# A change to a kernel

A Trainium2 kernel in raw Bass. Each change is traced through the code before it is run; then its result is given, and at the end why.

## The inputs

From the reference program:

~~~python
kernel_name = 'mk_vit_tower_d2_tok_img256_r4_3d72ec'
~~~

The reference program's inputs, by name, type and shape:

~~~text
x: float32 [64, 1, 64, 64]
L0_tok_W: float32 [64, 64]
L0_tok_b: float32 [64]
L0_attn_w_qkv: float32 [64, 192]
L0_attn_b_qkv: float32 [192]
L0_attn_w_proj: float32 [64, 64]
L0_attn_b_proj: float32 [64]
L0_attn_rel_pos_bias: float32 [8, 127]
L0_ffn_W_gat: float32 [64, 16]
L0_ffn_att_src: float32 [4, 4]
L0_ffn_att_dst: float32 [4, 4]
L0_ffn_b_gat: float32 [16]
L0_ffn_ln_gamma: float32 [16]
L0_ffn_ln_beta: float32 [16]
L0_ffn_W1: float32 [4, 64, 128]
L0_ffn_b1: float32 [4, 128]
L0_ffn_W2: float32 [4, 128, 64]
L0_ffn_b2: float32 [4, 64]
L0_ffn_edge_index: int32 [2, 262144]
L1_attn_Wq: float32 [64, 64]
L1_attn_bq: float32 [64]
L1_attn_Wk: float32 [64, 64]
L1_attn_bk: float32 [64]
L1_attn_Wv: float32 [64, 64]
L1_attn_bv: float32 [64]
L1_attn_Wl: float32 [64, 64]
L1_attn_bl: float32 [64]
L1_attn_gamma: float32 [64]
L1_attn_beta: float32 [64]
L1_ffn_gamma: float32 [64]
L1_ffn_beta: float32 [64]
L1_ffn_Wr: float32 [64, 8]
L1_ffn_br: float32 [8]
L1_ffn_W1: float32 [8, 64, 128]
L1_ffn_b1: float32 [8, 128]
L1_ffn_W2: float32 [8, 128, 64]
L1_ffn_b2: float32 [8, 64]
~~~

## The kernel

This version passes the check below. Parts that the changes do not touch are left out, as marked.

~~~python
import itertools
import math
from contextlib import ExitStack
import concourse.bass as bass
from concourse import mybir
F32 = mybir.dt.float32
BF16 = mybir.dt.bfloat16
F16 = mybir.dt.float16
I32 = mybir.dt.int32
ALU = mybir.AluOpType
ACT = mybir.ActivationFunctionType
AX = mybir.AxisListType
P = 128
D = 64
IMG = 64
WIN = 64
M = IMG * WIN
TILES = M // P
HD = 8
NH = D // HD
# ... lines 21 to 24 left out
EC = EDGES // P
EPS = 1e-5
GCH = 8
CCH = 24
# ... lines 29 to 45 left out
    first, last = GCH * j, GCH * j + GCH
# ... lines 47 to 65 left out
def bc(ap, n):
    return ap.unsqueeze(len(ap.shape)).broadcast_to([*ap.shape, n])
def bc_at(ap, axis, n):
    a = ap.unsqueeze(axis)
    return a.broadcast_to([*a.shape[:axis], n, *a.shape[axis + 1:]])
def equal(eng, out, index, values):
    pairs, n = out.shape[1], out.shape[2]
    return eng.tensor_tensor(out, bc_at(index[:, 0:n], 1, pairs),
                             bc_at(values.rearrange("p (c x) -> p c x", x=2), 2, n), ALU.is_equal)
def weighted_by(eng, out, onehot, values):
    return eng.tensor_tensor(out, onehot, bc_at(values.rearrange("p (c x) -> p c x", x=2), 2, out.shape[2]), ALU.mult)
class Memory:
    def __init__(self, nc, ctx):
        self.nc, self.ctx = nc, ctx
    def sb(self, name, shape, dt=F32):
        return self.ctx.enter_context(self.nc.sbuf_tensor(name, shape, dt))
    def ps(self, name, shape, dt=F32):
        return self.ctx.enter_context(self.nc.psum_tensor(name, shape, dt))
    def sem(self, name):
        return self.ctx.enter_context(self.nc.semaphore(name))
class Stage:
    cooling = []
    def __init__(self, mem):
        self.nc, self.ctx, self.signals = mem.nc, ExitStack(), []
        m = Memory(mem.nc, self.ctx)
        self.sb, self.ps = m.sb, m.ps
    def sem(self, name):
        self.signals.append(self.nc.alloc_semaphore(name=name))
        return self.signals[-1]
# ... lines 95 to 109 left out
def allocate_constants(mem, a, k):
# ... lines 111 to 114 left out
    k.relbias = mem.sb("relbias", [P, NH, WIN])
# ... lines 116 to 133 left out
    k.headmask = mem.sb("headmask", [P, 2, NH])
# ... lines 135 to 152 left out
    for x in range(2):
        half = slice(x * D, (x + 1) * D)
        loads += [
            (k.b2_cols[half, :], a["L1_ffn_b2"].rearrange("e d -> d e")),
            (k.affine[half, 0:1], a["L1_ffn_gamma"].rearrange("(p a) -> p a", a=1)),
            (k.affine[half, 1:2], a["L1_ffn_beta"].rearrange("(p a) -> p a", a=1)),
            (k.wr[half, :], a["L1_ffn_Wr"]),
            (k.w1[1][half], a["L1_ffn_W1"].rearrange("e d h -> d e h")),
# ... lines 161 to 175 left out
def tokenize(nc, mem, a, k, h, xT_all, edges, lists, loads):
# ... lines 177 to 181 left out
    pT = [mem.ps(f"patchT_ps{b}", [D, 8, P]) for b in range(2)]
    ph = [mem.ps(f"token_ps{b}", [P, 8, D]) for b in range(2)]
    weight_rows, weight_ps = mem.sb("wtok_rows", [D, D]), mem.ps("wtok_ps", [D, D])
    bias_rows, bias_ps = mem.sb("bias_rows", [WIN, NH, WIN]), mem.ps("bias_ps", [P, NH, WIN])
    reverse = mem.sb("reverse", [WIN, 2, WIN])
    loaded = [mem.sem(f"images_loaded{c}") for c in range(n)]
    weight_loaded, bias_loaded, constants_loaded = (
        mem.sem(f"{x}_loaded") for x in ("wtok", "window_bias", "constants"))
    filled, padded, xT_padded, selected, masked, picked, ones = (
        mem.sem(x) for x in ("constants_filled", "weights_padded", "xT_padded", "constants_selected",
                             "headmask_made", "pick_made", "patch_ones"))
    weight_turned, weight_ready, bias_turned, folds = (
        mem.sem(x) for x in ("wtok_turned", "wtok_ready", "window_bias_turned", "folds_made"))
    cut, turned, copied, mapped, saved = (
        mem.sem(f"patch_{x}") for x in ("cut", "turned", "copied", "mapped", "saved"))
    with nc.Block() as block:
        @block.sync
        def _(sp):
# ... lines 200 to 205 left out
            sp.dma_start(bias_rows[:], bass.AP(a["L0_attn_rel_pos_bias"].tensor, 0,
                                               [[1, WIN], [2 * WIN - 1, NH], [1, WIN]])).then_inc(bias_loaded, 16)
# ... lines 208 to 213 left out
        def _(pool):
            fills = ((k.ident, 0.0), (reverse, 0.0), (k.eps, EPS), (k.headmask, 1.0), (k.lower, 1.0),
# ... lines 216 to 223 left out
            pool.affine_select(reverse[:], reverse[:], [[0, 2], [1, WIN]], ALU.not_equal, 1.0,
                               base=1 - WIN, channel_multiplier=1).then_inc(selected, 1)
            pool.affine_select(k.headmask[:], k.headmask[:], [[-D, 2], [-HD, NH]], ALU.is_ge, 0.0,
# ... lines 227 to 234 left out
            pool.affine_select(k.headmask[:], k.headmask[:], [[D, 2], [HD, NH]], ALU.is_ge, 0.0,
                               base=HD - 1, channel_multiplier=-1).then_inc(masked, 1)
# ... lines 237 to 247 left out
        def _(pe):
# ... lines 249 to 251 left out
            for c in range(n):
# ... lines 253 to 262 left out
                elif c == 0:
                    pe.wait_ge(ones, 2)
# ... lines 265 to 273 left out
        def _(act):
# ... lines 275 to 281 left out
            act.activation(k.relbias[:], bias_ps[:], ACT.Copy)
        @block.vector
        def _(dve):
# ... lines 285 to 293 left out
            for b in range(2):
                dve.memset(xT[b][D:D + 1, :], 1.0).then_inc(ones, 1)
# ... lines 296 to 309 left out
            dve.tensor_copy(k.pick[:].rearrange("r p t (x m) -> r (p t x) m", x=2),
                            bc(k.pick_small[:].rearrange("r p t x -> r (p t x)"), D))
            dve.wait_ge(masked, 1)
            dve.tensor_tensor(k.headmask[:, 0, :], k.headmask[:, 0, :], k.headmask[:, 1, :], ALU.add)
def normalize(nc, mem, k, h, xn, xT, call, projections, weight=None, out=None, affine=None,
# ... lines 315 to 320 left out
    with nc.Block() as block:
        @block.vector
        def _(dve):
            def center(g):
                part = slice(8 * g, 8 * g + 8)
# ... lines 326 to 329 left out
                dve.tensor_tensor(xc[:, part, :], h[:, part, :], bc(s[:, 1, part], D), ALU.subtract)\
                    .then_inc(centered, 1)
            def square_sum(g):
                part = slice(8 * g, 8 * g + 8)
                dve.wait_ge(squared, groups + g + 1)
                dve.tensor_reduce(s[:, 2, part], sq[:, part, :], AX.X, ALU.add).then_inc(summed, 1)
            def invert(g):
                part = slice(8 * g, 8 * g + 8)
                dve.wait_ge(rooted, groups + g + 1)
                dve.reciprocal(s[:, 4, part], s[:, 3, part]).then_inc(inverted, 1)
            def save(c):
# ... lines 341 to 343 left out
                else:
                    dve.tensor_tensor(out[:, 4 * c:4 * c + 4, :].rearrange("p (t a) n -> p a t n", a=2),
                                      pj[c % 2][:, :, 0:2 * N].rearrange("p a (t n) -> p a t n", n=N),
                                      bc_at(bc_at(offset[:], 1, 2), 1, 2), ALU.add).then_inc(saved, 1)
# ... lines 348 to 360 left out
        def _(pool):
            for c in range(n):
                pool.wait_ge(inverted, groups + c // 2 + 1)
                if c > 1:
                    pool.wait_ge(turned, chunks + c - 1)
                part = slice(4 * c, 4 * c + 4)
                pool.tensor_tensor(xs[c % 2][:], xc[:, part, :], bc(s[:, 4, part], D), ALU.mult)\
                    .then_inc(scaled, 1)
        @block.scalar
        def _(act):
            def evacuate(c):
                act.wait_ge(turned, chunks + c + 1)
                x = xT[0:D, c * 512:(c + 1) * 512] if halves is None else halves[:, c * 256:(c + 1) * 256]
                if affine is None:
                    ins = act.activation(x, pT[c % 2][:], ACT.Copy)
                else:
                    ins = act.activation(x, pT[c % 2][:], ACT.Identity, bias=affine[:, 1:2], scale=affine[:, 0:1])
                ins.then_inc(evacuated, 1)
            for g in range(G + 3):
                if g < G:
                    part = slice(8 * g, 8 * g + 8)
                    act.wait_ge(centered, groups + g + 1)
                    act.activation(sq[:, part, :], xc[:, part, :], ACT.Square).then_inc(squared, 1)
                if 0 < g <= G:
                    part = slice(8 * g - 8, 8 * g)
                    act.wait_ge(summed, groups + g)
                    act.activation(s[:, 3, part], s[:, 2, part], ACT.Sqrt, bias=k.eps[:, 0:1], scale=1.0 / D)\
                       .then_inc(rooted, 1)
                if g > 2:
                    evacuate(2 * g - 6)
                    evacuate(2 * g - 5)
        @block.tensor
        def _(pe):
            def project(c):
                pe.wait_ge(evacuated, chunks + c + 1)
                if c > 1:
                    pe.wait_ge(saved, projected + c - 1)
                for t in range(4):
                    if halves is None:
                        tile = slice((4 * c + t) * P, (4 * c + t + 1) * P)
                        ins = pe.matmul(pj[c % 2][:, t, 0:N], xT[:, tile], weight)
                    else:
                        half, x = slice(t % 2 * D, (t % 2 + 1) * D), t // 2
                        ins = pe.matmul(pj[c % 2][:, t % 2, x * N:(x + 1) * N],
                                        halves[half, (2 * c + x) * P:(2 * c + x + 1) * P], weight[half])
                ins.then_inc(mapped, 1)
            for c in range(n):
                pe.wait_ge(scaled, chunks + c + 1)
                if c > 1:
                    pe.wait_ge(evacuated, chunks + c - 1)
                for t in range(4 if halves is None else 2):
                    rows = xs[c % 2][:, t, :] if halves is None else \
                        xs[c % 2][:, 2 * t:2 * t + 2, :].rearrange("p t d -> p (t d)")
                    ins = pe.transpose(pT[c % 2][:, t * P:(t + 1) * P], rows, k.ident[:])
                ins.then_inc(turned, 1)
                if N and c > 0:
                    project(c - 1)
            if N:
# ... lines 419 to 425 stand in the diff
    prT = [mem.sb(f"wa_probsT{b}", [P, NH // 2, P]) for b in range(2)]
    mx = [mem.sb(f"wa_max{b}", [P, NH]) for b in range(2)]
    rs = [mem.sb(f"wa_rsum{b}", [P, NH]) for b in range(2)]
    o = [mem.sb(f"wa_o{b}", [P, D]) for b in range(2)]
    oT = [mem.sb(f"wa_oT{b}", [D + 1, P]) for b in range(2)]
    qkv_ps = [mem.ps("wa_qkv_ps", [P, 512])] * 2
    edges.stage(mem)
    s_ps = [mem.ps(f"wa_s_ps{b}", [P, NH, WIN]) for b in range(2)]
    t_ps = [mem.ps(f"wa_t_ps{b}", [P, NH // 2, P]) for b in range(2)]
# ... lines 435 to 444 stand in the diff
        @block.sync
        def _(sp):
            edges.store_lo(sp)
        @block.gpsimd
        def _(pool):
            def keys(c, b, first):
# ... lines 451 to 458 stand in the diff
                for b in range(2):
                    keys(2 * i + b, b, False)
        @block.tensor
        def _(pe):
            def qkv(c, b, first):
                if c:
                    pe.wait_ge(qk_ready, c)
                    pe.wait_ge(vbd_ready, c)
                pe.sem_inc(k.pe_passed, 1)
                for r in range(2):
                    half = xT[:, c * P + r * WIN:c * P + (r + 1) * WIN]
                    for j in range(2):
                        pe.matmul(qkv_ps[b][r * D:(r + 1) * D, j * WIN:(j + 1) * WIN],
                                  k.wqkv[:, j * D:(j + 1) * D], half)
                for r in range(2):
                    window = xT[:, c * P + r * WIN:c * P + (r + 1) * WIN]
                    for t in range(2):
                        out = qkv_ps[b][t * WIN:(t + 1) * WIN, 2 * D + r * (D // 2):2 * D + (r + 1) * (D // 2)]
                        ins = pe.matmul(out.rearrange("s (g d) -> s g d", d=HD), window,
                                        k.wqkv[:, 2 * D:3 * D].rearrange("k (g t d) -> k t g d", t=2, d=HD)[:, t])
                ins.then_inc(qkv_done, 1)
            def scores(c, b, first):
                pe.wait_ge(qk_ready, c + 1)
                pe.wait_ge(kbd_ready, c + 1)
# ... lines 483 to 491 stand in the diff
                if not first:
                    pe.wait_ge(probsT_ready, c - 1)
                for g in range(NH // 2):
                    ins = pe.transpose(t_ps[b][:, g, :], pr[b][:, 2 * g:2 * g + 2, :], k.ident[:])
                ins.then_inc(probs_turned, 1)
            def values(c, b, first):
                pe.wait_ge(probsT_ready, c + 1)
                pe.wait_ge(vbd_ready, c + 1)
                if not first:
                    pe.wait_ge(added, c - 1)
                for r in range(2):
                    for g in range(NH // 2):
                        ins = pe.matmul(o_ps[b][r * WIN:(r + 1) * WIN, OW * g:OW * (g + 1)],
                                        prT[b][:, g, r * WIN:(r + 1) * WIN], vbd[b][:, r, g])
                ins.then_inc(o_done, 1)
            def turn_out(c, b):
                pe.wait_ge(o_scaled, c + 1)
                pe.sem_inc(k.pe_passed, 1)
                pe.transpose(o_ps[b][0:D, 128:256], o[b][:], k.ident[:]).then_inc(o_turned, 1)
            def project(c, b):
                pe.wait_ge(oT_ready, c + 1)
                pe.matmul(o_ps[b][:, 256:256 + D], oT[b][:], k.wproj[:]).then_inc(proj_done, 1)
            def step(c, b, first=False, start=False, end=False):
                turn(c, b, first)
                if not end:
                    qkv(c + 2, b, False)
                if not start:
                    turn_out(c - 1, 1 - b)
                values(c, b, first)
                if not start:
                    project(c - 1, 1 - b)
                if not end:
                    scores(c + 2, b, False)
                edges.multiply(pe, c, k)
            pe.wait_ge(ones, 6)
            qkv(0, 0, True)
            qkv(1, 1, True)
            scores(0, 0, True)
            scores(1, 1, True)
            step(0, 0, first=True, start=True)
            step(1, 1, first=True)
            for c in range(2, n - 2):
                step(c, c % 2)
            step(n - 2, 0, end=True)
            step(n - 1, 1, end=True)
            turn_out(n - 1, 1)
            project(n - 1, 1)
        @block.scalar
        def _(act):
            act.wait_ge(zeroed, 2)
            def queries(c, b, first):
                act.wait_ge(qkv_done, c + 1)
                if not first:
                    act.wait_ge(scores_done, c - 1)
                act.activation(qk[b][:].rearrange("d j s -> d (j s)"), qkv_ps[b][:, 0:2 * WIN],
                               ACT.Copy).then_inc(qk_ready, 1)
            def values(c, b, first):
                if not first:
                    act.wait_ge(o_done, c - 1)
                v = qkv_ps[b][:, 2 * D:3 * D].rearrange("s (r g d) -> s r g d", r=2, d=HD)
                for t in range(2):
                    half = slice(t * WIN, (t + 1) * WIN)
                    act.activation(vbd[b][half, :, :, t, 0:HD], v[half], ACT.Copy)\
                       .then_inc((v0_ready, vbd_ready)[t], 1)
            def probs(c, b, first):
                act.wait_ge(max_done, c + 1)
                if not first:
                    act.wait_ge(probs_turned, c - 1)
                for h in range(NH):
                    ins = act.activation(pr[b][:, h, :], sc[b][:, h, :], ACT.Exp, bias=mx[b][:, h:h + 1], scale=-1.0)
                ins.then_inc(exp_done, 1)
            def turned(c, b, first):
                act.wait_ge(probs_turned, c + 1)
                if not first:
                    act.wait_ge(o_done, c - 1)
                act.activation(prT[b][:], t_ps[b][:], ACT.Copy).then_inc(probsT_ready, 1)
            def outT(c, b):
                act.wait_ge(o_turned, c + 1)
                act.activation(oT[b][0:D, :], o_ps[b][0:D, 128:256], ACT.Copy).then_inc(oT_ready, 1)
            def step(c, b, first=False, start=False, end=False, last=False):
                turned(c, b, first)
                if not end:
                    queries(c + 2, b, False)
                if not start:
                    outT(c - 1, 1 - b)
                if not last:
                    probs(c + 1, 1 - b, start)
                if not end:
                    values(c + 2, b, False)
            for b in range(2):
                queries(b, b, True)
                values(b, b, True)
            probs(0, 0, True)
            step(0, 0, first=True, start=True)
            step(1, 1, first=True)
            with act.Fori(1, n // 2 - 1) as i:
                for b in range(2):
                    step(2 * i + b, b)
            step(n - 2, 0, end=True)
            step(n - 1, 1, end=True, last=True)
            outT(n - 1, 1)
        @block.vector
        def _(dve):
            def bias(c, b, first):
                dve.wait_ge(scores_done, c + 1)
                if not first:
                    dve.wait_ge(exp_done, c - 1)
                dve.scalar_tensor_tensor(sc[b][:], s_ps[b][:], -float(HD) ** -0.5, k.relbias[:], ALU.mult,
                                         ALU.subtract).then_inc(biased, 1)
                dve.wait_ge(biased, c + 1)
                dve.tensor_reduce(mx[b][:], sc[b][:], AX.X, ALU.min).then_inc(max_done, 1)
            def scale(c, b, first):
                dve.wait_ge(o_done, c + 1)
                out = o_ps[b][:, 0:NH * (HD + 1)].rearrange("q (h d) -> q h d", d=HD + 1)
                dve.reciprocal(rs[b][:], out[:, :, HD]).then_inc(rsum_done, 1)
                dve.wait_ge(rsum_done, c + 1)
                if not first:
                    dve.wait_ge(o_turned, c - 1)
                dve.tensor_tensor(o[b][:].rearrange("q (h d) -> q h d", d=HD), out[:, :, 0:HD],
                                  bc(rs[b][:], HD), ALU.mult).then_inc(o_scaled, 1)
            def add(c, b):
                dve.wait_ge(proj_done, c + 1)
                dve.tensor_tensor(h[:, bass.ds(c, 1), :].rearrange("p a d -> p (a d)"),
                                  h[:, bass.ds(c, 1), :].rearrange("p a d -> p (a d)"),
# ... lines 616 to 621 stand in the diff
                    dve.memset(vbd[b][x * WIN:(x + 1) * WIN, :, :, x, HD:HD + 1], 1.0).then_inc(ones, 1)
                dve.memset(oT[b][D:D + 1, :], 1.0).then_inc(ones, 1)
            for b in range(2):
                bias(b, b, True)
            for c in range(n):
                b = c % 2
                edges.now = c
                for _ in range(3):
                    next(lists, None)
                scale(c, b, c < 2)
                if c > 0:
                    add(c - 1, 1 - b)
                if c + 2 < n:
                    bias(c + 2, b, False)
            add(n - 1, 1)
class EdgeLists:
    def __init__(self, mem, nc):
        self.scratch = mem.sb("edge_scratch", [P, 3 * EC + REST])
        self.src, self.dst = (self.scratch[:, x * EC:x * EC + EC].bitcast(I32) for x in range(2))
        self.room = mem.sb("list_onehots", [P, GCH * P * RING + GCH * RCH * REACH * RING + GCH * RCH * REACH // 2
                                            + 4 * RC], BF16)
        self.keys, self.other = mem.sb("edge_keys", [P, EC]), mem.sb("edge_other", [P, EC])
        self.lasts = self.scratch[:, 2 * EC:3 * EC]
        self.rest = self.scratch[:, 3 * EC:3 * EC + REST]
        self.more, self.eight = mem.sb("edge_more", [P, XC]), mem.sb("edge_eight", [P, 8])
        self.last_found = mem.sb("last_found", [P, LC])
        self.digits = [self.scratch[:, x * LC:x * LC + LC].bitcast(I32) for x in range(2)]
        self.late_digits = [self.room[:].bitcast(F32)[:, 8192 + x * RC:8192 + x * RC + RC].bitcast(I32) for x in range(2)]
        self.last_lo, self.last_hi = mem.sb("last_dst_lo", [P, LC], BF16), mem.sb("last_dst_hi", [P, LC], BF16)
        self.counts, self.before = mem.sb("found_counts", [P, TILES]), mem.sb("found_before", [P, TILES])
        self.low, self.high = mem.sb("reach_low", [P, RC]), mem.sb("reach_high", [P, RC])
        self.lower, self.iota16 = mem.sb("lower_partitions", [P, P]), mem.sb("iota_fp16", [P, P], F16)
        self.iota_rep = mem.sb("iota_fp16_twice", [P, P, 2], F16)
        self.iota_p, self.iota_far = mem.sb("iota_partition", [P, 1]), mem.sb("iota_partition_far", [P, 1])
        self.ones = mem.sb("all_ones", [P, P])
        self.src_index, self.slot_lo = mem.sb("slot_src_index", [P, SC], I32), mem.sb("slot_dst_lo", [P, SC])
        self.near, self.far = (mem.sb(f"slot_{x}_lo", [P, RCHUNKS, SIDE], F16) for x in ("near", "far"))
        self.loT = mem.sb("slot_dst_lo_T", [P, 2, P], BF16)
        self.found = mem.sb("edge_found", [P, RC])
        self.lo_dram = nc.dram_tensor("slot_lo_dram", (SC, P), BF16, kind="Internal").ap()
        self.stat, self.top = mem.sb("edge_stat", [P, 2]), mem.sb("edge_top", [P, 2])
        self.lim = mem.sb("edge_limits", [P, 2], I32)
        self.limits = mem.sb("edge_trips", [P, 2], I32)
        (self.loaded, self.step, self.reduced, self.counted, self.found_more, self.passed, self.filled,
         self.bucketed, self.prefixed, self.move_ready, self.moved, self.decoded, self.turned, self.turned_out,
         self.lo_stored) = (mem.sem("edges_" + x) for x in (
             "loaded", "step", "rest_reduced", "rest_counted", "more_found", "vector_waits_passed", "reach_filled",
             "bucketed", "prefixed", "move_ready", "moved", "decoded", "lo_turned", "lo_turned_out", "lo_stored"))
        self.done = 0
        self.now = -1
    def load(self, sp, edges):
        edges = edges.rearrange("a (p c) -> a p c", p=P)
        sp.dma_start(self.src, edges[0]).then_inc(self.loaded, 16)
        sp.dma_start(self.dst, edges[1]).then_inc(self.loaded, 16)
    def stage(self, mem):
        self.bank = mem.ps("edge_bank", [P, 512])
# ... lines 678 to 683 left out
        row, col = GCH * P, GCH * RCH * REACH
# ... lines 685 to 693 left out
    def constants(self, pool):
        for j in range(FOUND_CHUNKS):
            low, high = reach(j)
            part = slice(GCH * j, GCH * j + GCH)
            pool.memset(self.low[:, part], float(low)).then_inc(self.filled, 1)
            pool.memset(self.high[:, part], float(high)).then_inc(self.filled, 1)
# ... lines 700 to 705 left out
        pool.memset(self.ones[:], 1.0).then_inc(self.filled, 1)
# ... lines 707 to 710 left out
        pool.tensor_copy(self.iota_rep[:], bc(self.iota16[:], 2)).then_inc(self.filled, 1)
# ... lines 712 to 723 left out
    def form(self, dve, k):
# ... lines 725 to 727 left out
        self.after(dve, dve.tensor_scalar(A, self.src, float(M - 1), 1.0, ALU.min, ALU.add))
        self.after(dve, dve.scalar_tensor_tensor(B, self.dst, float(M), A, ALU.mult, ALU.add))
        yield
        self.after(dve, dve.scalar_tensor_tensor(B, self.dst, float(M), B, ALU.is_lt, ALU.mult))
        yield
        self.after(dve, dve.scalar_tensor_tensor(L, A, float(M), B, ALU.is_equal, ALU.mult))
# ... lines 734 to 736 left out
        half, quarter = self.scratch[:, 0:EC // 2], self.scratch[:, EC // 2:EC // 4 * 3]
        self.halve(dve, A, rest[:, 1024:2048], half)
        yield
        self.halve(dve, half, rest[:, 512:1024], quarter)
        self.halve(dve, quarter, rest[:, 256:512], rest[:, 0:256])
        yield
        half = self.scratch[:, EC:EC + EC // 2]
        self.halve(dve, L, rest[:, EC + 512:EC + 1536], half)
        yield
        self.halve(dve, half, rest[:, EC:EC + 512], self.last_found[:, 0:512])
        yield
        pool = rest[:, EC + 1536:EC + 1536 + REAL_POOL]
        at = 0
# ... lines 750 to 773 left out
        for t in range(TILES):
            x, y = columns(t)
            dve.tensor_scalar(self.match[:, t, 0:y - x], bucket[:, x:y], float(t + 1), 0.0, ALU.is_equal, ALU.add,
# ... lines 777 to 812 left out
        for j in range(FOUND_CHUNKS):
# ... lines 814 to 819 left out
            part, iota = slice(GCH * j, GCH * j + GCH), self.iota_rep[:]
# ... lines 821 to 854 left out
        self.split(dve, slice(0, 512), self.digits)
# ... lines 856 to 870 left out
        self.split(dve, slice(512, LC), self.late_digits)
# ... lines 872 to 879 left out
    def multiply(self, pe, c, k):
        slots = self.bank[:, 0:2 * SC].rearrange("p (x c) -> p x c", x=2)
        if c == PREFIX_STEP:
# ... lines 883 to 885 left out
            pe.matmul(before[:, 1::2], self.ones[:], self.counts[:, 0::2], start=False, stop=True,
# ... lines 887 to 912 left out
    def find_more(self, dve):
# ... lines 914 to 916 left out
        self.after(dve, dve.tensor_scalar(lim[:, 1:2], self.top[:, 0:1], float(GX - 1), None, ALU.add))
# ... lines 918 to 931 left out
def graph_router(nc, mem, a, k, hg, edges, lists, xT, ys, gates):
# ... lines 933 to 946 left out
    step = mem.sem("nodes_step")
    src_ready, dst_ready, max_ready, top_ready, table_ready, nobody_ready = (
        mem.sem(x) for x in ("src_rows_ready", "dst_rows_ready", "src_max_ready", "src_top_ready", "dst_table_ready",
                             "nobody_ready"))
    src_stored, last_loaded, dst_stored = (
        mem.sem(x) for x in ("src_rows_stored", "last_row_loaded", "dst_rows_stored"))
    self_shift, last_shift, self_exp, last_exp = (
        mem.sem(x) for x in ("self_shifted", "last_shifted", "self_exp", "last_exp"))
    sview = srow[:, :, W:NSRC]
    dview, mview = drow[:, :, 0:GH], drow[:, :, GH:NDST]
    acc = mem.ps("edge_acc", [P, 2, 512])
# ... lines 958 to 970 left out
    wide, half = P * CCH, D * CCH
    clo = [room[:, b * wide:b * wide + half].rearrange("p (c q x) -> p c q x", c=CCH // 2, x=2) for b in range(2)]
    chi = [room[:, b * wide + half:(b + 1) * wide].rearrange("p (c q x) -> p c q x", c=CCH // 2, x=2)
# ... lines 974 to 994 left out
    both = [loop.ps(f"edge_both{b}", [P, 512]) for b in range(2)]
# ... lines 996 to 1000 left out
    h_ps = [loop.ps(f"moe0_h_ps{b}", [P, 512]) for b in range(2)]
    y_ps = [loop.ps(f"moe0_y_ps{b}", [P, 512]) for b in range(2)]
    (dst_done, dst_taken, added, leaky, shifted, exp_done, weighted, first_part, part_left, second_part, parts_ready,
     summed, taken, finished) = (mem.sem("edge_" + x) for x in (
         "dst_done", "dst_taken", "added", "leaky", "shifted", "exp_done", "weighted", "first_part", "part_left",
         "second_part", "parts_ready", "summed", "taken", "finished"))
    clo_ready, chi_ready, counted, iota_ready, count_grouped = (
        mem.sem("count_" + x) for x in ("lo_ready", "hi_ready", "used", "iota_ready", "grouped"))
    h_done, gelu_done, y_done, y_saved = (mem.sem("moe0_" + x) for x in ("h_done", "gelu_done", "y_done", "y_saved"))
    gathered = [mem.sem(f"edge_gathered{b}") for b in range(3)]
    lo_loaded, lo_matched = [mem.sem(f"edge_lo_loaded{b}") for b in range(2)], mem.sem("edge_lo_matched")
    near_matched, near_ready, far_ready = (mem.sem("edge_" + x) for x in ("near_matched", "near_ready", "far_ready"))
    (more_step, more_keyed, more_src, more_dst, more_shifted, more_exp, more_ready, more_used) = (
        mem.sem("more_" + x) for x in ("step", "keyed", "src_gathered", "dst_gathered", "shifted", "exp", "ready",
# ... lines 1015 to 1020 left out
    with nc.Block() as block:
        @block.vector
        def _(dve):
# ... lines 1024 to 1029 left out
            def chunk(c):
# ... lines 1031 to 1036 left out
                dve.tensor_tensor(ee[b][:, 0], src[:, :, W:NSRC], ad[b][:, :, 0:GH], ALU.add).then_inc(added, 1)
                dve.wait_ge(added, c + 1)
# ... lines 1039 to 1043 left out
                dve.tensor_tensor(val[b][:, :, :, 0:GE], src[:, :, 0:W].rearrange("p c (h e) -> p c h e", e=GE),
                                  bc(val[b][:, :, :, GE], GE), ALU.mult).then_inc(weighted, 1)
# ... lines 1046 to 1073 left out
            def count(c):
# ... lines 1075 to 1077 left out
                part = slice(CCH * c, CCH * c + CCH)
# ... lines 1079 to 1084 left out
            def more(i):
# ... lines 1086 to 1094 left out
                follow(dve.tensor_tensor(xolo[:], bc_at(k.iota_lo[:], 1, GX), bc(xlo[:], P), ALU.is_equal), 5)
                follow(dve.tensor_tensor(xohi[:], bc_at(k.iota_lo[:, 0:TILES], 1, GX), bc(xhi[:], TILES),
# ... lines 1097 to 1104 left out
                follow(dve.tensor_tensor(xval[:, :, :, 0:GE], xgs[:, :, 0:W].rearrange("p c (h e) -> p c h e", e=GE),
                                         bc(xval[:, :, :, GE], GE), ALU.mult), 10)
                dve.tensor_tensor(xspread, bc_at(xval[:].rearrange("p c h e -> p c (h e)"), 2, TILES),
                                  bc(xohi[:], NV), ALU.mult).then_inc(more_ready, 1)
# ... lines 1109 to 1111 left out
            after(dve.tensor_tensor(prod, hg[:], bc_at(k.att_src[:], 1, TILES), ALU.mult))
# ... lines 1113 to 1117 left out
            after(dve.tensor_tensor(prod, hg[:], bc_at(k.att_dst[:], 1, TILES), ALU.mult))
            after(dve.tensor_reduce(dview, prod.rearrange("p t (h e) -> p t h e", e=GE), AX.X, ALU.add))
            dve.wait_ge(top_ready, 1)
            after(dve.tensor_tensor(e[:, 0], dview, bc_at(top[:], 1, TILES), ALU.add))
# ... lines 1122 to 1132 left out
            dve.tensor_copy(iota_twice, bc(iota16[:], 2)).then_inc(iota_ready, 1)
# ... lines 1134 to 1138 left out
            after(dve.tensor_tensor(e[:, 1], dview, bc_at(last[:, W:NSRC], 1, TILES), ALU.add))
# ... lines 1140 to 1142 left out
            after(dve.tensor_tensor(own[:, :, :, 0:GE], hg[:].rearrange("p t (h e) -> p t h e", e=GE),
                                    bc(own[:, :, :, GE], GE), ALU.mult))
            dve.wait_ge(last_exp, 1)
            for hh in range(GH):
                after(dve.tensor_tensor(from_last[:, :, hh, 0:GE], bc_at(last[:, hh * GE:(hh + 1) * GE], 1, TILES),
                                        bc(from_last[:, :, hh, GE], GE), ALU.mult))
# ... lines 1149 to 1256 left out
        def _(pe):
            def fetch(c):
# ... lines 1259 to 1263 left out
                for j in range(RCH):
                    rows, cols = dst_ps[b][:, j].rearrange("p s f -> p (s f)"), slice(j * P, (j + 1) * P)
# ... lines 1266 to 1308 left out
            for c in range(RCHUNKS):
# ... lines 1310 to 1318 left out
                if c == MIDDLE:
                    pe.wait_ge(edges.found_more, 3)
                    trips = pe.value_load(edges.limits[0:1, 1:2], min_val=1, max_val=XC // GX)
                    with pe.Fori(0, trips) as i:
                        pe.wait_ge(more_ready, i + 1)
                        for j in range(GX):
                            rows = xspread[:, j].rearrange("p t v -> p (t v)")
                            for half in range(2):
                                ins = pe.matmul(acc[:, half, 0:HALF], xolo[:, j, :],
                                                rows[:, half * HALF:(half + 1) * HALF], start=False, stop=False,
# ... lines 1329 to 1345 left out
    centered, squared, var_ready, std_ready = (
        mem.sem(f"agg_{x}") for x in ("centered", "squared", "var_ready", "std_ready"))
    fstep = mem.sem("agg_step")
    with nc.Block() as block:
        @block.vector
        def _(dve):
# ... lines 1352 to 1359 left out
            after(dve.tensor_tensor(flat, flat, bc(counts[:], NV), ALU.mult))
# ... lines 1361 to 1363 left out
            for half in range(2):
                part = own[:, half * 16:(half + 1) * 16].rearrange("p t h e -> p (t h e)")
                after(dve.tensor_tensor(part, part, acc[:, half, 0:HALF], ALU.add))
            after(dve.tensor_scalar(rden[:], own[:, :, :, GE], 1e-16, None, ALU.add))
            after(dve.reciprocal(rden[:], rden[:]))
            after(dve.tensor_tensor(agg.rearrange("p t (h e) -> p t h e", e=GE), own[:, :, :, 0:GE],
                                    bc(rden[:], GE), ALU.mult))
            after(dve.tensor_tensor(agg, agg, bc_at(k.b_gat[:], 1, TILES), ALU.add))
            after(dve.tensor_reduce(st[:, 0], agg, AX.X, ALU.add))
            after(dve.tensor_scalar(st[:, 1], st[:, 0], 1.0 / W, None, ALU.mult))
            dve.tensor_tensor(nrm, agg, bc(st[:, 1], W), ALU.subtract).then_inc(centered, 1)
# ... lines 1375 to 1378 left out
            after(dve.tensor_tensor(agg, nrm, bc(st[:, 4], W), ALU.mult))
            after(dve.tensor_tensor(agg, agg, bc_at(k.ln_gamma[:], 1, TILES), ALU.mult))
            after(dve.tensor_tensor(agg, agg, bc_at(k.ln_beta[:], 1, TILES), ALU.add))
# ... lines 1382 to 1390 left out
    with nc.Block() as block:
        @block.vector
        def _(dve):
            top.shift(dve)
            for _ in top.choose(dve, slice(0, TILES)):
# ... lines 1396 to 1399 left out
class TopTwo:
    def __init__(self, mem, lower, E, scores, gates, name):
        self.ahead, self.same = (mem.sb(f"{name}_{x}", [P, TILES, E, E]) for x in ("ahead", "same"))
        self.sel, self.z = (mem.sb(f"{name}_{x}", [P, TILES, E]) for x in ("sel", "z"))
        self.s = mem.sb(f"{name}_top", [P, 3, TILES])
        self.step, self.shifted, self.exp_done = (
            mem.sem(f"{name}_choose_{x}") for x in ("step", "shifted", "exp_done"))
# ... lines 1407 to 1412 left out
    def shift(self, dve):
        self.after(dve, dve.tensor_reduce(self.s[:, 0], self.scores[:], AX.X, ALU.max))
        dve.tensor_tensor(self.z[:], self.scores[:], bc(self.s[:, 0], self.E), ALU.subtract).then_inc(self.shifted, 1)
# ... lines 1416 to 1418 left out
    def choose(self, dve, tiles):
        E, scores, sel = self.E, self.scores[:, tiles], self.sel[:, tiles]
        same, ahead = self.same[:, tiles], self.ahead[:, tiles]
        others, own = bc_at(scores, 2, E), bc(scores, E)
# ... lines 1423 to 1426 left out
        self.after(dve, dve.tensor_tensor(flat, flat, bc_at(low, 1, tiles.stop - tiles.start), ALU.mult))
# ... lines 1428 to 1436 left out
        self.after(dve, dve.tensor_tensor(self.gates[:, tiles], sel, bc(self.s[:, 2, tiles], E), ALU.mult))
        yield
def combine(nc, mem, k, ys, gates, h):
# ... lines 1440 to 1445 left out
    g_ps = [mem.ps(f"gate0_T_ps{b}", [4 * R, P]) for b in range(2)]
    G_ps = [[mem.ps(f"gate0_G_ps{p}{b}", [P, 512]) for b in range(2)] for p in range(2)]
    f_ps = [mem.ps(f"gate0_fold_ps{b}", [P, 4, D]) for b in range(2)]
    split, zeroed, turned, copied, spread, gated, folded, added = (
        mem.sem("combine_" + x) for x in ("split", "zeroed", "turned", "copied", "spread", "gated", "folded", "added"))
    with nc.Block() as block:
        @block.gpsimd
        def _(pool):
            pool.memset(parts[:, :, :, E0:E1], 0.0).then_inc(zeroed, 1)
        @block.vector
        def _(dve):
# ... lines 1457 to 1469 left out
            def add(c):
                dve.wait_ge(folded, c + 1)
                tiles = h[:, 4 * c:4 * c + 4, :]
                dve.tensor_tensor(tiles, tiles, f_ps[c % 2][:], ALU.add).then_inc(added, 1)
# ... lines 1474 to 1491 left out
        def _(pe):
# ... lines 1493 to 1505 left out
            def fold(c):
                pe.wait_ge(gated, 2 * c + 2)
                if c > 1:
                    pe.wait_ge(added, c - 1)
# ... lines 1510 to 1514 left out
            pe.wait_ge(zeroed, 1)
# ... lines 1516 to 1525 left out
def experts(nc, mem, k, x2, logits, gates, h, out):
# ... lines 1527 to 1539 left out
    h_ps = [mem.ps(f"moe1_h_ps{b}", [P, 2, 512]) for b in range(2)]
    y_ps = [mem.ps(f"moe1_y_ps{b}", [P, 512]) for b in range(2)]
    G_ps, small_ps = mem.ps("moe1_G_ps", [P, 512]), mem.ps("moe1_small_ps", [P, 512])
    g_ps, f_ps = small_ps[0:4 * R, 0:2 * P].rearrange("r (s q) -> r s q", s=2), small_ps[:, 2 * P:4 * P]
    (cleared, picked, pick_ready, split, g_turned, gT_ready, spread, G_ready, h_done, gelu_done, y_done, weighted,
     added, folded, summed) = (mem.sem("moe1_" + x) for x in (
         "cleared", "picked", "pick_ready", "split", "g_turned", "gT_ready", "spread", "G_ready", "h_done",
         "gelu_done", "y_done", "weighted", "added", "folded", "summed"))
    stored = mem.sem("output_stored")
    with nc.Block() as block:
        @block.tensor
        def _(pe):
            def hidden(u):
# ... lines 1553 to 1555 left out
                for a in range(2):
                    half = slice(a * D, (a + 1) * D)
                    ins = pe.matmul(h_ps[u % 2][:, a], w1[half, e, :], x2[half, i * 512:(i + 1) * 512])
# ... lines 1559 to 1585 left out
            def fold(v):
                i, s = divmod(v, 2)
                pe.wait_ge(added, E * (i + 1))
# ... lines 1589 to 1612 left out
        def _(act):
# ... lines 1614 to 1631 left out
            act.activation(pick[:].rearrange("r e t (a m) -> r (e t a) m", a=2),
                           bc(pick_small[:].rearrange("r e t a -> r (e t a)"), D), ACT.Copy).then_inc(pick_ready, 1)
# ... lines 1634 to 1645 left out
        def _(dve):
            def weigh(u):
# ... lines 1648 to 1650 left out
                if u > 1:
                    dve.wait_ge(added, u - 1)
# ... lines 1653 to 1658 left out
            def form_gates(i):
                tiles = slice(8 * i, 8 * i + 8)
# ... lines 1661 to 1687 left out
        def _(pool):
# ... lines 1689 to 1694 left out
            for u in range(UNITS):
                i, e = divmod(u, E)
                pool.wait_ge(weighted, u + 1)
                if e == 0:
                    if i > 1:
                        pool.wait_ge(folded, 2 * i - 2)
                    pool.tensor_copy(acc[i % 2][:], tmp[u % 2][:]).then_inc(added, 1)
                else:
                    pool.wait_ge(added, u)
                    pool.tensor_tensor(acc[i % 2][:], acc[i % 2][:], tmp[u % 2][:], ALU.add).then_inc(added, 1)
        @block.sync
        def _(sp):
            tokens = out.rearrange("(t r) s d -> (r s) t d", r=2)
            for i in range(4):
                sp.wait_ge(summed, 2 * i + 2)
                tiles = slice(i * TILES // 4, (i + 1) * TILES // 4)
                sp.dma_start(tokens[:, tiles, :], h[:, tiles, :]).then_inc(stored, 16)
            sp.wait_ge(stored, 64)
def image_attention(nc, mem, k, xT, yT, stats):
    xs = [mem.sb(f"ia_x{b}", [P, 4, 2, WIN]) for b in range(2)]
    qk = [mem.sb(f"ia_qk{b}", [P, 2, 4, WIN]) for b in range(2)]
    v = [mem.sb(f"ia_v{b}", [WIN, 8, D]) for b in range(2)]
    sc = [mem.sb(f"ia_scores{b}", [P, 4, WIN]) for b in range(2)]
    ex = [mem.sb(f"ia_exp{b}", [P, 4, WIN]) for b in range(2)]
    pr = [mem.sb(f"ia_probs{b}", [P, 4, WIN]) for b in range(2)]
    prT = [mem.sb(f"ia_probsT{b}", [WIN, 4, P]) for b in range(2)]
    oT = [mem.sb(f"ia_oT{b}", [P, 512]) for b in range(2)]
    mx, sm, rs = ([mem.sb(f"ia_{x}{b}", [P, 4]) for b in range(2)] for x in ("max", "sum", "rsum"))
    qk_ps = [mem.ps(f"ia_qk_ps{b}", [P, 512]) for b in range(2)]
    v_ps = [mem.ps(f"ia_v_ps{b}", [D, 512]) for b in range(2)]
    s_ps = [mem.ps(f"ia_s_ps{b}", [P, 4, WIN]) for b in range(2)]
    t_ps = [mem.ps(f"ia_t_ps{b}", [WIN, 4, P]) for b in range(2)]
    names = ("x_ready", "qk_done", "v_done", "qk_ready", "v_ready", "scores_done", "max_done", "shifted", "exp_done",
             "sum_done", "rsum_done", "probs_done", "turned", "probsT_ready", "o_done", "oT_ready", "y_done",
             "y_saved", "counted", "ones", "xs_zeroed", "oT_zeroed")
    (x_ready, qk_done, v_done, qk_ready, v_ready, scores_done, max_done, shifted, exp_done, sum_done, rsum_done,
     probs_done, turned, probsT_ready, o_done, oT_ready, y_done, y_saved, counted, ones, xs_zeroed, oT_zeroed) = (
         mem.sem("ia_" + x) for x in names)
# ... lines 1733 to 1743 left out
    with nc.Block() as block:
        @block.gpsimd
        def _(pool):
# ... lines 1747 to 1751 left out
            def normal(c, b, first):
# ... lines 1753 to 1755 left out
                pool.tensor_tensor(pr[b][:], ex[b][:], bc(rs[b][:], WIN), ALU.mult).then_inc(probs_done, 1)
# ... lines 1757 to 1769 left out
        def _(pe):
            def queries(c, b, first):
                pe.wait_ge(x_ready, c + 1)
                if not first:
                    pe.wait_ge(oT_ready, c - 1)
# ... lines 1775 to 1787 left out
            def scores(c, b, first):
# ... lines 1789 to 1792 left out
                for p in range(2):
                    for r in range(2):
                        half = slice(r * D, (r + 1) * D)
                        pe.matmul(s_ps[b][half, p, :], qk[b][half, 0, p, :], qk[b][half, 1, p, :])
            def more_scores(b):
                for p in range(2, 4):
                    for r in range(2):
                        half = slice(r * D, (r + 1) * D)
                        ins = pe.matmul(s_ps[b][half, p, :], qk[b][half, 0, p, :], qk[b][half, 1, p, :])
# ... lines 1802 to 1810 left out
            def values_out(c, b):
# ... lines 1812 to 1814 left out
                for w in range(8):
                    ins = pe.matmul(qk_ps[b][0:D, w * WIN:(w + 1) * WIN], v[b][:, w, :],
                                    prT[b][:, w // 2, w % 2 * WIN:(w % 2 + 1) * WIN])
                ins.then_inc(o_done, 1)
            def project(c, b):
                pe.wait_ge(oT_ready, c + 1)
# ... lines 1821 to 1833 left out
            pe.wait_ge(ones, 2)
# ... lines 1835 to 1842 left out
        def _(act):
            def queries(c, b, first):
# ... lines 1845 to 1847 left out
                act.activation(qk[b][:].rearrange("d j a s -> d (j a s)"), qk_ps[b][:], ACT.Copy)\
                   .then_inc(qk_ready, 1)
            def values_in(c, b, first):
                act.wait_ge(v_done, c + 1)
                if not first:
                    act.wait_ge(o_done, c - 1)
                act.activation(v[b][:].rearrange("s w d -> s (w d)"), v_ps[b][:], ACT.Copy).then_inc(v_ready, 1)
            def exps(c, b, first):
# ... lines 1856 to 1858 left out
                act.activation(ex[b][:], sc[b][:], ACT.Exp, scale=1.0 / D).then_inc(exp_done, 1)
            def turn(c, b, first):
                act.wait_ge(turned, c + 1)
                if not first:
                    act.wait_ge(o_done, c - 1)
                act.activation(prT[b][:], t_ps[b][:], ACT.Copy).then_inc(probsT_ready, 1)
            def output(c, b, first):
                act.wait_ge(o_done, c + 1)
                if not first:
                    act.wait_ge(y_done, c - 1)
                act.activation(oT[b][0:D, :], qk_ps[b][0:D, :], ACT.Copy).then_inc(oT_ready, 1)
# ... lines 1870 to 1884 left out
        def _(dve):
# ... lines 1886 to 1888 left out
            for b in range(2):
                dve.memset(oT[b][D:D + 1, :], 1.0).then_inc(ones, 1)
            def shift(c, b, first):
                dve.wait_ge(scores_done, c + 1)
                dve.tensor_reduce(mx[b][:], s_ps[b][:], AX.X, ALU.max).then_inc(max_done, 1)
# ... lines 1894 to 1896 left out
                dve.tensor_tensor(sc[b][:], s_ps[b][:], bc(mx[b][:], WIN), ALU.subtract).then_inc(shifted, 1)
# ... lines 1898 to 1917 left out
def batch_norm_add(nc, mem, k, xT, yT, stats, h):
# ... lines 1919 to 1922 left out
    t_ps = [mem.ps(f"bn_ps{b}", [P, 4, D]) for b in range(2)]
    step, var_ready, std_ready, scaled, relued, summed, turned, added = (
        mem.sem("bn_" + x) for x in ("step", "var_ready", "std_ready", "scaled", "relued", "summed", "turned", "added"))
    n = 8
    with nc.Block() as block:
        @block.vector
        def _(dve):
# ... lines 1930 to 1945 left out
            def add(c, b):
                dve.wait_ge(turned, c + 1)
                dve.tensor_tensor(h[:, bass.ts(c, 4), :], h[:, bass.ts(c, 4), :], t_ps[b][:], ALU.add)\
                   .then_inc(added, 1)
# ... lines 1950 to 1976 left out
        def _(pe):
            def turn(c, b, first):
                pe.wait_ge(summed, c + 1)
                if not first:
                    pe.wait_ge(added, c - 1)
# ... lines 1982 to 1988 left out
def program(nc, a, out):
    Stage.cooling = []
    with ExitStack() as ctx:
        mem = Memory(nc, ctx)
# ... lines 1993 to 2003 left out
        k.pe_passed, k.pool_passed = mem.sem("tensor_waits_passed"), mem.sem("gpsimd_waits_passed")
        def stage():
            return Stage(mem)
        k.ln_sems = [mem.sem(f"ln_{x}") for x in (
# ... lines 2008 to 2010 left out
        def norm(name, **kw):
            with stage() as m:
                if "halves" in kw:
                    k.ln_pT = [m.ps(f"{name}_pT{b}", [P, 256]) for b in range(2)]
                    k.ln_pj = [m.ps(f"{name}_pj{b}", [P, 2, 512]) for b in range(2)]
                else:
                    k.ln_pT = [m.ps(f"{name}_pT{b}", [D, 512]) for b in range(2)]
                    k.ln_pj = [m.ps(f"{name}_pj{b}", [P, 4, GH * GE]) for b in range(2)]
# ... lines 2019 to 2057 left out
def kernel(**inputs):
# ... lines 2059 to 2067 left out
    out = nc.dram_tensor("out_h", (IMG, WIN, D), F32, kind="ExternalOutput").ap()
    program(nc, args, out)
    return run_bass_kernel_spmd(nc, [arrays], core_ids=[0]).results[0]["out_h"]
~~~

## The check

Each version is built for the chip and then run in the instruction-level simulator with its race detector on. The run must end, and the outputs must be finite and agree with the reference within bounds. A version can fail by a data race, a semaphore race, a deadlock, NaN or inf, wrong values, a read of memory that it has not written, or a refusal by the build. The simulator fills memory that was never written with NaN and refuses most reads of bytes that still belong to an earlier tile. The race detector takes semaphore waits and drains, with what follows from them, as order. Queue order serves between TensorE's matmuls and transposes, except in the row-tile case below; on another engine it does not order a compute instruction's write after an earlier compute instruction's read, whatever the distance. It also counts as data races, when nothing orders them, two engines on one PSUM bank and 32-partition quadrant, reads included; two matmuls from different row tiles of one tiling mode into one bank and quadrant; and two Pool instructions in which different Q7 cores both read or both write the same 16 partitions, the cores being counted from each operand's start partition. A wait on an engine's compute instruction covers its earlier compute instructions. Most reads of SBUF or PSUM bytes last written under another tensor's name are refused, padding included.

## Change 1, to the kernel above

~~~diff
--- before.py
+++ after.py
@@ -419,7 +419,8 @@
                 project(n - 1)
 def window_attention(nc, mem, k, xT, h, edges, lists):
     qk = [mem.sb(f"wa_qk{b}", [P, 2, WIN]) for b in range(2)]
-    kbd = [mem.sb(f"wa_kbd{b}", [P, NH, WIN]) for b in range(2)]
+    kbd = [mem.sb(f"wa_kbd{b}", [P, NH // 2, WIN]) for b in range(2)]
+    mask = mem.sb("wa_headmask", [P, NH // 2])
     vbd = [mem.sb(f"wa_vbd{b}", [P, 2, NH // 2, 2, HD + 1]) for b in range(2)]
     sc = [mem.sb(f"wa_scores{b}", [P, NH, WIN]) for b in range(2)]
     pr = [mem.sb(f"wa_probs{b}", [P, NH, WIN]) for b in range(2)]
@@ -435,10 +436,10 @@
     o_ps = [mem.ps(f"wa_o_ps{b}", [P, 512]) for b in range(2)]
     names = ("qkv_done", "qk_ready", "kbd_ready", "v0_ready", "vbd_ready", "scores_done", "biased",
              "max_done", "exp_done", "rsum_done", "probs_turned", "probsT_ready",
-             "o_done", "o_scaled", "o_turned", "oT_ready", "proj_done", "added", "zeroed", "ones")
+             "o_done", "o_scaled", "o_turned", "oT_ready", "proj_done", "added", "zeroed", "ones", "mask_ready")
     (qkv_done, qk_ready, kbd_ready, v0_ready, vbd_ready, scores_done, biased, max_done,
      exp_done, rsum_done, probs_turned, probsT_ready, o_done, o_scaled, o_turned, oT_ready,
-     proj_done, added, zeroed, ones) = (mem.sem("wa_" + x) for x in names)
+     proj_done, added, zeroed, ones, mask_ready) = (mem.sem("wa_" + x) for x in names)
     n = TILES
     OW = 2 * (HD + 1)
     with nc.Block() as block:
@@ -451,8 +452,9 @@
                 pool.wait_ge(qk_ready, c + 1)
                 if not first:
                     pool.wait_ge(scores_done, c - 1)
-                pool.tensor_tensor(kbd[b][:], bc_at(qk[b][:, 1, :], 1, NH),
-                                   bc(k.headmask[:, 0, :], WIN), ALU.mult).then_inc(kbd_ready, 1)
+                pool.tensor_tensor(kbd[b][:], bc_at(qk[b][:, 1, :], 1, NH // 2),
+                                   bc(mask[:], WIN), ALU.mult).then_inc(kbd_ready, 1)
+            pool.wait_ge(mask_ready, 1)
             for b in range(2):
                 keys(b, b, True)
             with pool.Fori(1, n // 2) as i:
@@ -483,9 +485,11 @@
                 if not first:
                     pe.wait_ge(biased, c - 1)
                 pe.sem_inc(k.pe_passed, 1)
-                for r in range(2):
-                    half = slice(r * D, (r + 1) * D)
-                    ins = pe.matmul(s_ps[b][half], qk[b][half, 0, :], kbd[b][half])
+                for g in range(2):
+                    for r in range(2):
+                        dims = slice(r * D + g * D // 2, r * D + (g + 1) * D // 2)
+                        heads = slice(g * NH // 2, (g + 1) * NH // 2)
+                        ins = pe.matmul(s_ps[b][r * WIN:(r + 1) * WIN, heads, :], qk[b][dims, 0, :], kbd[b][dims])
                 ins.then_inc(scores_done, 1)
             def turn(c, b, first):
                 pe.wait_ge(exp_done, c + 1)
@@ -616,6 +620,8 @@
                                   o_ps[b][:, 256:256 + D], ALU.add).then_inc(added, 1)
             for b in range(2):
                 dve.memset(vbd[b][:], 0.0).then_inc(zeroed, 1)
+            dve.tensor_tensor(mask[:], k.headmask[:, 0, 0:NH // 2], k.headmask[:, 0, NH // 2:NH],
+                              ALU.add).then_inc(mask_ready, 1)
             dve.wait_ge(zeroed, 2)
             for b in range(2):
                 for x in range(2):
~~~

### Trace

1. The diff, hunk by hunk.
- Hunk 1: `kbd[b]` shrinks from [128, 8, 64] to [128, 4, 64]; new SBUF tensor `mask` [128, 4] fp32.
- Hunk 2: new semaphore `mask_ready`.
- Hunk 3: Pool `keys` multiplies `qk[b][:, 1, :]`, broadcast 4 times, by `mask`; `pool.wait_ge(mask_ready, 1)` precedes the first `keys`.
- Hunk 4: `scores` goes from two matmuls (K=64, 512 columns) to four (K=32, 256 columns) into `s_ps[b]`; `scores_done` stays on the last.
- Hunk 5: VectorE writes `mask` from two slices of `k.headmask[:, 0, :]` and increments `mask_ready`.

2. Does `mask` hold the right values?
The two `affine_select` lines keep `headmask[p, x, h]` where p − 64x − 8h ≥ 0 and 7 − p + 64x + 8h ≥ 0, starting from the fill 1.0.
After `headmask[:, 0, :] += headmask[:, 1, :]`, entry [p, h] is 1 exactly when h = (p mod 64) // 8.
So `mask[p, j]` = headmask[p, j] + headmask[p, j+4] is 1 when ((p mod 64) // 8) mod 4 = j.
p = 0: j = 0. p = 31: j = 3. p = 32: head 4, j = 0. p = 127: head 7, j = 3. Each row has one 1, in the expected column.

3. Do the four matmuls compute the old scores?
`g * D // 2` parses as (g·64)//2 = 32g, and `g * NH // 2` as 4g.
- g=0, r=0: dims 0:32, heads 0:4, output partitions 0:64.
- g=0, r=1: dims 64:96, heads 0:4, output partitions 64:128.
- g=1, r=0: dims 32:64, heads 4:8, output partitions 0:64.
- g=1, r=1: dims 96:128, heads 4:8, output partitions 64:128.

Column (j, s) of a matmul sums q[d]·k[d, s]·mask[d, j] over 32 dims, which selects the 8 dims of head 4g + j. That is what the 64-dim version gave with the 8-wide mask. The arithmetic is unchanged.

4. Do the written-bits spoil anything?
Each matmul is a single one on its own columns: 0:256 for g=0, 256:512 for g=1. The defaults of `start` and `stop` are not printed. The Trainium skill, PSUM — Partial Sum Buffer, states that a first matmul clears bits over its bank and quadrants but leaves data. With that flag set, g=1 clears the bits of the g=0 columns, which nothing accumulates onto afterwards. All 128 × 512 elements are written before `scores_done`.

5. Who writes `mask` before its first read?
VectorE writes all of [128, 4] under that name, then `mask_ready` goes 0 → 1 once. Pool passes `pool.wait_ge(mask_ready, 1)` before `keys(0, 0, True)`, and the `Fori` trips follow that wait. One increment meets one wait, so the semaphore is unambiguous. VectorE issues the write after two memsets and before any wait, so no cycle forms.

6. Neighbours of the new VectorE instruction.
Before it stand the memsets of `vbd[b]`, after it `dve.wait_ge(zeroed, 2)`; neither touches `mask` or `headmask`. Its inputs are fp32 SBUF slices that both start at partition 0. The last write of `headmask` is the VectorE add at the end of `tokenize`, with no increment; its order against the new read is not traced here.

7. The Pool operands.
Output [128, 4, 64], `bc_at(qk[b][:, 1, :], 1, 4)` gives [128, 4, 64], `bc(mask[:], 64)` gives [128, 4, 64]. All are SBUF and start at partition 0, so core k reads and writes partitions 16k to 16k+15 in every trip. Reuse of `kbd[b]`: trip c = 2 waits `scores_done` ≥ 1, c = 31 waits ≥ 30, the increment of scores(c − 2). That increment sits on the fourth matmul, and a wait on an engine's compute instruction covers its earlier compute instructions. The overwrite is ordered.

8. Are the matmul operands legal?
`lhsT` is [32, 64] and `rhs` is [32, 4, 64], both starting at partition 0, 64, 32 or 96; outputs start at 0 or 64; N = 256 ≤ 512. The Trainium skill, TensorE: Matmul & The Clock Gate, allows tile positions at 0, 32, 64 and 96, with the row taken from the operands' SBUF start and the column from the PSUM start. Positions (row, column) are (0, 0), (64, 64), (32, 0), (96, 64), all within that list. Space: `kbd` falls by 2 KiB per partition, `mask` adds 16 bytes, PSUM is as before.

9. Do two row tiles meet in one bank and quadrant?
`s_ps[b]` is [128, 8, 64] fp32: 512 × 4 = 2048 bytes per partition, the size of one bank.
Before the change, r=0 used rows 0:64 into quadrants 0 and 1, and r=1 used rows 64:128 into quadrants 2 and 3. The row tiles differed, but the quadrants were disjoint.
After the change, in the first call `scores(0, 0, True)`:
- matmul 1: row tile 0, quadrants 0 and 1, bytes 0:1024.
- matmul 2: row tile 64, quadrants 2 and 3, bytes 0:1024.
- matmul 3: row tile 32, quadrants 0 and 1, bytes 1024:2048.
- matmul 4: row tile 96, quadrants 2 and 3, bytes 1024:2048.

Matmuls 1 and 3 have the same shape (K=32, M=64), hence the same tiling mode, different row tiles, and the same bank and quadrants. Matmuls 2 and 4 pair likewise. The loop body holds only `pe.matmul`; no wait or drain stands between the four, and only the last carries an increment. The Trainium skill, PSUM — Partial Sum Buffer, says different row tiles cannot access one bank together, that software must synchronise them, and that a different address in the same bank and quadrant still collides. The check excludes row tiles from TensorE queue order and counts this pair as a data race.

10. Could the tensor straddle two banks, separating the halves?
The passing version wrote `s_ps[b][half]` as one 512-column fp32 output, and one matmul output must fit in one bank. `s_ps[b]` therefore fills exactly one bank, and both column halves lie in it. The conflict of step 9 stands, for c = 0 and every later c up to 31.

11. Weighing.
Values, shapes, the `mask_ready` handshake and space all hold. A build refusal over the 32-row tile at partition 96 would come earlier, but the printed position rule admits it. The order of the `headmask` read is not traced and carries no verdict. The row-tile pair of matmuls 1 and 3 in `scores(0, 0, True)` is unordered on every schedule and is reached in the first chunk. The version should build and then be stopped by the race detector with a PSUM bank conflict on `s_ps[0]`.

Verdict before the run: it fails with a data race (chance of passing: 6 in 100).

### Result

The version failed with a data race.

~~~text
PsumBankConflict: PSUM bank conflict (core 0): PE WRITE(wa_s_ps0) and the earlier PE WRITE(wa_s_ps0) both use PSUM bank 2, partitions 0-31, and nothing orders them: the earlier instruction is PE instruction #115 and engine PE is only synchronized with PE instructions through #106. PSUM collision: two Tensor Engine matmuls from different row tiles (stationary operands at SBUF partitions 0 and 32, tiling mode 32x64) write the same PSUM bank quadrant (partitions 0-63 and 0-63) without ordering. The PE array runs different row tiles of one tiling mode concurrently; on trn2 this is NRT error 1004 (PSUM_COLLISION) at 4 or more fp32 columns per matmul and silently wrong sums at 1-2 columns.
Prior Instruction I-650 :  PE Matmult out=[dt.float32@wa_s_ps0_set:[[512, 64], [1, 256]]] in=[dt.float32@wa_kbd0_set:[[256, 32], [1, 256]], dt.float32@wa_qk0_set:[[128, 32], [1, 64]]] start_tensor_calc=True stop_tensor_calc=True tile_size=(32, 64) tile_position=(0, 0) 
Current Instruction I-652 :  PE Matmult out=[dt.float32@wa_s_ps0_set+256:[[512, 64], [1, 256]]] in=[dt.float32@wa_kbd0_set+8192:[[256, 32], [1, 256]], dt.float32@wa_qk0_set+4096:[[128, 32], [1, 64]]] start_tensor_calc=True stop_tensor_calc=True tile_size=(32, 64) tile_position=(32, 0) 
~~~

## Trying a fix

Step 9 found this: matmuls 1 and 3 of `scores` are I-650 and I-652, row tiles 0 and 32, on `wa_s_ps0`, bank 2. The repair must supply completion order between the g=0 and g=1 matmuls; a semaphore there keeps the halved `kbd` and existing `scores_done` counts.

~~~diff
--- before.py
+++ after.py
@@ -437,8 +437,9 @@
     names = ("qkv_done", "qk_ready", "kbd_ready", "v0_ready", "vbd_ready", "scores_done", "biased",
              "max_done", "exp_done", "rsum_done", "probs_turned", "probsT_ready",
-             "o_done", "o_scaled", "o_turned", "oT_ready", "proj_done", "added", "zeroed", "ones", "mask_ready")
+             "o_done", "o_scaled", "o_turned", "oT_ready", "proj_done", "added", "zeroed", "ones", "mask_ready",
+             "half_done")
     (qkv_done, qk_ready, kbd_ready, v0_ready, vbd_ready, scores_done, biased, max_done,
      exp_done, rsum_done, probs_turned, probsT_ready, o_done, o_scaled, o_turned, oT_ready,
-     proj_done, added, zeroed, ones, mask_ready) = (mem.sem("wa_" + x) for x in names)
+     proj_done, added, zeroed, ones, mask_ready, half_done) = (mem.sem("wa_" + x) for x in names)
     n = TILES
     OW = 2 * (HD + 1)
@@ -491,4 +492,7 @@
                         heads = slice(g * NH // 2, (g + 1) * NH // 2)
                         ins = pe.matmul(s_ps[b][r * WIN:(r + 1) * WIN, heads, :], qk[b][dims, 0, :], kbd[b][dims])
+                    if g == 0:
+                        ins.then_inc(half_done, 1)
+                        pe.wait_ge(half_done, c + 1)
                 ins.then_inc(scores_done, 1)
             def turn(c, b, first):
~~~

The increment sits on matmul 2 and its wait also covers matmul 1, so matmuls 3 and 4 start after both. Calls run once each for c = 0 to 31, so the count is c + 1 at each wait, and no other engine is needed to release it. The new risk is one more semaphore in the stage. It is likely harmless. Chance of passing: 88 in 100.

The patched version passed the check.

The run confirms that the added wait cures the fault, though the patched version was not run on a chip. It gives up any overlap between the g=0 and g=1 matmuls. The sentence above that the repair "must supply completion order" is too strong: separate banks for the two `g` halves would also do, but this stage's tensors already fill all eight. The check reported no race at the `headmask` read.

## Why change 1 failed

The rule that decides the case comes from the Trainium skill, PSUM — Partial Sum Buffer: different row tiles may not write one bank and quadrant together, whatever the columns, and software has to keep them apart. In the original kernel the two row tiles wrote partitions 0:64 and 64:128, disjoint quadrants.

A run on a chip would be affected: that page reports error 1004 for such a pair at 4 or more fp32 columns, and these write 256 (not run on a chip).

The trace in hindsight. The forecast was right, by the right cause, and step 9 decided it. Step 10's single bank is confirmed as bank 2.

Step 4 rested on unprinted defaults; the message shows `start_tensor_calc=True` and `stop_tensor_calc=True`. Step 6 left the order of the `headmask` write untraced; the race reported is a different one, and the patched version, which keeps that read, passed. The doubt in step 11 about a refusal at partition 96 is settled: the version was built and ran. The pair of matmuls 2 and 4 is not named in the message; the patched version's wait orders it too.

To carry over. When a matmul is split along K into pieces whose operands start at different SBUF partitions, list row tile, PSUM bank and quadrants for each piece. Two row tiles of one tiling mode that write one bank and quadrant need a wait or an explicit drain between them, or outputs in separate banks or quadrants; disjoint columns do not help.
